# A change to a kernel

A Trainium2 kernel in raw Bass. Each change is traced through the code before it is run; then its result is given, and at the end why.

## The inputs

From the reference program:

~~~python
kernel_name = 'mk_early_fusion_d1_tok_img1024_r4_b84700'
~~~

The reference program's inputs, by name, type and shape:

~~~text
x: float32 [32, 3, 96, 96]
txt: float32 [32, 32, 256]
L0_tok_W: float32 [256, 768]
L0_tok_b: float32 [256]
L0_tok_class_token: float32 [1, 1, 256]
L0_tok_pos_embedding: float32 [1, 37, 256]
L0_attn_wq_lat: float32 [256, 64]
L0_attn_wk_lat: float32 [256, 64]
L0_attn_wv_lat: float32 [256, 64]
L0_attn_wq_heads: float32 [64, 256]
L0_attn_wk_heads: float32 [64, 256]
L0_attn_wv_heads: float32 [64, 256]
L0_attn_w_proj: float32 [256, 256]
L0_attn_b_proj: float32 [256]
L0_ffn_ln_g: float32 [256]
L0_ffn_ln_b: float32 [256]
L0_ffn_bn_g: float32 [256]
L0_ffn_bn_b: float32 [256]
L0_ffn_bn_mean: float32 [256]
L0_ffn_bn_var: float32 [256]
L0_ffn_Wr: float32 [256, 8]
L0_ffn_br: float32 [8]
L0_ffn_W_down: float32 [8, 256, 64]
L0_ffn_b_down: float32 [8, 64]
L0_ffn_W_up: float32 [8, 64, 256]
L0_ffn_b_up: float32 [8, 256]
~~~

## The kernel

This version passes the check below. Parts that the changes do not touch are left out, as marked.

~~~python
from contextlib import ExitStack
import numpy as np
import concourse.bass as bass
from concourse import mybir
ALU = mybir.AluOpType
ACT = mybir.ActivationFunctionType
F32 = mybir.dt.float32
BF16 = mybir.dt.bfloat16
I32 = mybir.dt.int32
U32 = mybir.dt.uint32
AX_X = mybir.AxisListType.X
ds = bass.ds
P = 128
B = 32
NPATCH, NTXT = 36, 32
T = 1 + NPATCH + NTXT
TP = T + 1
C = 256
KC = C // P
KX = 3 * 16 * 16 // P
RT = 4
NPT, NTT = NPATCH // RT, NTXT // RT
# ... lines 23 to 52 stand in the diff
        h0c = sb("h0c", [B, C])
        xT = sb("xT", [P, KC, B * TP])
# ... lines 55 to 61 stand in the diff
        wlqv = sb("wlqv", [P, KC, P])
        wlk = sb("wlk", [P, KC, P])
        whq = sb("whq", [LAT, C])
        whk = sb("whk", [LAT, C])
        whv = sb("whv", [P, C])
        latqv = sb("latqv", [P, GN])
        latk = sb("latk", [P, GN])
        wp = sb("wp", [P, KC, C])
        bp = sb("bp", [P, C])
        tokb = sb("tokb", [P, C])
# ... lines 72 to 81 left out
        wsel = sb("wsel", [P, G, WPK])
        hid = sb("hid", [HID + 1, G, T])
        xh = sb("xh", [P, 3, 2, C])
        xhc = sb("xhc", [B, C])
        st = sb("st", [P, 3, 2, 6])
        mv = sb("mv", [P, 3, 2, 2])
        sd = sb("sd", [P, 3, 2])
        rs = sb("rs", [P, 3, 2])
        ytile = sb("ytile", [P, 2, KC, P])
        h1 = sb("h1", [P, 2, C])
        zh = sb("zh", [P, 2, C])
        area = sb("area", [P, KX * C + 3 * KX * P + NPT * C])
# ... lines 94 to 107 stand in the diff
        ntop = sb("ntop", [B, 1])
        ex = sb("ex", [B, EXPERTS])
        exs = sb("exs", [B, 1])
        exr = sb("exr", [B, 1])
        pr = sb("pr", [B, EXPERTS])
        ptop = sb("ptop", [B, 8])
        pidx = sb("pidx", [B, 8], U32)
        gate_col = sb("gate_col", [B, P])
        idx_col = sb("idx_col", [B, 1])
        gate = sb("gate", [P, B])
        idx = sb("idx", [1, B], I32)
# ... lines 119 to 128 stand in the diff
        cls_dve, cls_sqrt, cls_x, bn_dve = sem("cls_dve"), sem("cls_sqrt"), sem("cls_x"), sem("bn_dve")
# ... lines 130 to 145 stand in the diff
            def load_patch(j, t):
                sp.dma_start(xin[:, t, :, :], patches[j, :, :, :]).then_inc(l_x[t], 16)
            load_patch(0, 0)
            sp.dma_start(wt[:, KX // 2:KX, :], wtok[:, KX // 2:KX, :]).then_inc(l_wt, 16)
            load_patch(1, 1)
            load_patch(2, 2)
            sp.dma_start(tokb[:, :], tok_b).then_inc(l_tokb, 16)
            sp.dma_start(posb, pos_rows).then_inc(l_pos, 16)
            for j in range(3, NPT):
                sp.wait_ge(patch_mm, j - 2)
                load_patch(j, j % 3)
            sp.dma_start(wall[:, :, :], experts).then_inc(l_wall, 16)
            with sp.Fori(0, NG) as i:
                sp.wait_ge(out_done, i * G + G)
                sp.dma_start(out[ds(i, 1), :, :].rearrange("o p n -> (o p) n"),
                             oT[:, ds(i, 1), :, :].rearrange("p o k n -> p (o k n)")).then_inc(stored, 16)
            sp.wait_ge(stored, 16 * NG)
        @block.gpsimd
        def _(pool):
            pool.memset(ident[:, :], 0.0).then_inc(consts, 1)
            pool.memset(ident_bf[:, :], 0.0).then_inc(consts, 1)
            pool.memset(head_of_row[:, :], 1.0).then_inc(consts, 1)
            pool.memset(seq_of_row[:, :], 1.0).then_inc(consts, 1)
# ... lines 169 to 175 stand in the diff
                pool.affine_select(out=m[:, :], in_=m[:, :], compare_op=ALU.is_ge, fill=0.0, base=0,
                                   pattern=[[-per, cnt]], channel_multiplier=1).then_inc(consts, 1)
                pool.wait_ge(consts, IDENTITIES + 1 + 2 * n)
                pool.affine_select(out=m[:, :], in_=m[:, :], compare_op=ALU.is_ge, fill=0.0, base=per - 1,
                                   pattern=[[per, cnt]], channel_multiplier=-1).then_inc(consts, 1)
            pad = xT[:, :, :].rearrange("p k (b t) -> p k b t", t=TP)[:, :, :, T:TP]
            pool.memset(pad, 0.0).then_inc(consts, 1)
            pool.wait_ge(l_pos, 16)
# ... lines 184 to 218 stand in the diff
                                 y4[:, :, :, ds(1 + j * RT, RT)]).then_inc(ytile_cp, 1)
            pool.wait_ge(yT_cp, B)
            gather_ytile(0, 0)
            gather_ytile(1, 1)
            with pool.Fori(1, NT // 2) as i:
                for t in range(2):
                    pool.wait_ge(proj_mm, i * 2 + t)
                    gather_ytile(i * 2 + t, t)
            pool.wait_ge(proj_mm, NT)
            gather_ytile(NT - 1, 0)
            pool.wait_ge(l_wall, 16)
            pool.wait_ge(r_dve, 11)
            def pick(b, t):
                e = pool.value_load(idx[0:1, ds(b, 1)], min_val=0, max_val=EXPERTS - 1)
                pool.tensor_copy(wsel[:, t:t + 1, :], wall[:, ds(e, 1), :]).then_inc(wsel_cp, 1)
            for t in range(G):
                pick(t, t)
            with pool.Fori(1, NG) as i:
                for t in range(G):
                    pool.wait_ge(up_mm, i * G + t - G + 1)
                    pick(i * G + t, t)
        @block.scalar
        def _(act):
            act.dma_start(wt[:, 0:KX // 2, :], wtok[:, 0:KX // 2, :]).then_inc(l_wt, 16)
            act.dma_start(h0c[:, :], cls_tok).then_inc(l_cls, 16)
            act.dma_start(xhc[:, :], pos_cls).then_inc(l_cls, 16)
            act.dma_start(colp[:, :, :], cols).then_inc(l_cols, 16)
# ... lines 246 to 252 stand in the diff
            act.dma_start(whk[:, :], w_heads_k).then_inc(l_wattn, 16)
            act.dma_start(whv[LAT:P, :], w_heads_v).then_inc(l_wattn, 16)
            act.dma_start(wp[:, :, :], w_proj).then_inc(l_wproj, 16)
            act.dma_start(bp[:, :], b_proj).then_inc(l_wproj, 16)
            x4 = xT[:, :, :].rearrange("p k (b t) -> p k b t", t=TP)
            act.wait_ge(consts, FILLED)
            act.wait_ge(bn_dve, 1)
            act.activation(bn_tmp[:, :], bn_scale[:, :], ACT.Sqrt).then_inc(cls_sqrt, 1)
            act.wait_ge(cls_dve, 3)
            act.activation(sd[0:B, 0, 0:1], mv[0:B, 0, 0, 1:2], ACT.Sqrt, bias=eps_col[0:B, :]).then_inc(cls_sqrt, 1)
            act.wait_ge(xpose_a, 1)
            act.copy(x4[:, :, :, 0:1].rearrange("p k b o -> p k (b o)"),
                     ps[:, 6, 0:KC * B].rearrange("p (k b) -> p k b", k=KC)).then_inc(xT_done, 1)
            def evac_tiles(j, t, with_txt=True):
                act.wait_ge(xpose_a, j + 2)
                for u, at in ((0, 1), (1, 1 + NPATCH)):
                    if u and not with_txt:
                        continue
                    last = act.copy(
                        x4[:, :, :, j * RT + at:(j + 1) * RT + at],
# ... lines 273 to 278 left out
            for j in range(NPT):
                deviations(j, j % 3)
                if j:
                    evac_tiles(j - 1, (j - 1) % 3)
            evac_tiles(NPT - 1, (NPT - 1) % 3, with_txt=False)
            def latqv_out(g, first=False):
                act.wait_ge(latqv_mm, g + 1)
                if not first:
                    act.wait_ge(q_mm, g)
# ... lines 288 to 328 stand in the diff
            r4 = h1T[:, :, :].rearrange("p k (b t) -> p k b t", t=TP)
            def deviation_c(n, s, rows):
                act.wait_ge(aggr_c, n + 1)
                act.activation(sd[0:rows, s, 0:1], mv[0:rows, s, 0, 1:2], ACT.Sqrt, bias=eps2_col[0:rows, :],
                               scale=1.0 + EPS).then_inc(sqrt_c, 1)
            def evac_c(n, s, at, cnt):
                act.wait_ge(xpose_c, n + 1)
                for k in range(KC):
                    act.activation(z4[:, k, :, ds(at, cnt)],
# ... lines 338 to 340 left out
                src = ps[:, 6 + s, 0:KC * B * cnt].rearrange("p (k b s) -> p k b s", k=KC, s=cnt)
                if cnt == 1:
                    act.copy(r4[:, :, :, 0], src[:, :, :, 0]).then_inc(h1T_cp, 1)
                else:
                    act.copy(r4[:, :, :, ds(at, cnt)], src).then_inc(h1T_cp, 1)
# ... lines 346 to 348 left out
            with act.Fori(0, (NT - 3) // 2) as i:
# ... lines 350 to 357 left out
            act.activation(ex[:, :], lg[:, :], ACT.Exp, bias=ntop[:, :], accum_out=exs[:, :]).then_inc(r_act, 1)
            act.wait_ge(hid_ones, 1)
            def relu(b, t, first=False):
                act.wait_ge(down_mm, b + 1)
                if not first:
                    act.wait_ge(up_mm, b - G + 1)
                act.activation(hid[0:HID, t, :], ps[0:HID, t % 2, 0:T], ACT.Relu,
                               bias=wsel[0:HID, t, WPK - 1:WPK]).then_inc(relu_done, 1)
            for t in range(G):
                relu(t, t, first=True)
            with act.Fori(1, NG) as i:
                for t in range(G):
                    relu(i * G + t, t)
        @block.tensor
        def _(pe):
            pe.wait_ge(consts, IDENTITIES)
            pe.wait_ge(cls_x, 1)
            for k in range(KC):
                last = nc.tensor.transpose(ps[:, 6, k * B:(k + 1) * B], xhc[:, k * P:(k + 1) * P],
                                           ident[0:B, 0:B])
            last.then_inc(xpose_a, 1)
            def products(j, t, turn, first=False):
# ... lines 380 to 382 left out
                for k in range(KX):
                    last = nc.tensor.matmul(ps[:, t, 0:C], xin[:, t, k, :], wt[:, k, :], start=(k == 0),
                                            stop=(k == KX - 1))
                last.then_inc(patch_mm, 1)
            def transposes(j, t, first=False, with_txt=True):
# ... lines 388 to 390 left out
                for u in range(2 if with_txt else 1):
                    for k in range(KC):
                        c = (2 * u + k) * P
                        last = nc.tensor.transpose(ps[:, 3 + t, c:c + P], xh[:, t, u, k * P:(k + 1) * P],
                                                   ident[:, :])
                last.then_inc(xpose_a, 1)
            pe.wait_ge(l_wt, 32)
            for j in range(NPT):
# ... lines 399 to 401 left out
            transposes(NPT - 1, (NPT - 1) % 3, with_txt=False)
            def latents(g, first=False):
                cols_ = ds(g * GN, GN)
# ... lines 405 to 416 left out
            def heads(g, first=False):
                pe.wait_ge(latqv_cp, g + 1)
                for u in range(2):
                    if not first:
                        pe.wait_ge((v_cpd, v_cpa)[u], g)
                    for w in range(2):
                        s = 2 * u + w
                        last = nc.tensor.matmul(ps[0:TP, 6 + u, w * C:(w + 1) * C],
                                                latqv[LAT:P, s * TP:(s + 1) * TP], whv[LAT:P, :],
                                                start=True, stop=True)
                    last.then_inc(v_mm, 1)
                if not first:
                    pe.wait_ge(q_cp, g)
# ... lines 430 to 434 left out
                if not first:
                    pe.wait_ge(k_cp, g)
# ... lines 437 to 439 left out
                last.then_inc(k_mm, 1)
            pe.wait_ge(l_wattn, 16 * 5)
            pe.wait_ge(xT_done, NPT + 1)
            pe.wait_ge(consts, PADDING)
            latents(0, first=True)
            latents(1)
            heads(0, first=True)
            with pe.Fori(1, NG - 1) as i:
# ... lines 448 to 524 stand in the diff
                if not cls:
                    pe.wait_ge(ytile_cp, n)
                for k in range(KC):
                    lhsT = y4[:, k, :, 0] if cls else ytile[:, 1 - s, k, :]
                    last = nc.tensor.matmul(ps[0:rows, s, 0:C], lhsT, wp[:, k, :], start=(k == 0),
                                            stop=(k == KC - 1))
                last.then_inc(proj_mm, 1)
            def ln2_out(n, s, cls=False, end=False):
                rows = B if cls else P
                pe.wait_ge(zh_done, n + 1)
                for k in range(KC):
                    nc.tensor.transpose(ps[:, 2 + s, k * rows:(k + 1) * rows], zh[0:rows, s, k * P:(k + 1) * P],
                                        ident[0:rows, 0:rows])
                for k in range(KC):
                    nc.tensor.transpose(ps[:, 6 + s, k * rows:(k + 1) * rows], h1[0:rows, s, k * P:(k + 1) * P],
                                        ident[0:rows, 0:rows])
                for k in range(KC):
                    last = nc.tensor.matmul(ps[:, 4 + k, 0:B], zh[0:rows, s, k * P:(k + 1) * P],
                                            ident[0:B, 0:B] if cls else seq_of_row[:, :], start=cls, stop=end,
                                            skip_group_check=True)
                last.then_inc(xpose_c, 1)
            pe.wait_ge(yT_cp, B)
            pe.wait_ge(l_wproj, 32)
# ... lines 548 to 558 left out
            with pe.Fori(1, (NT - 3) // 2) as i:
# ... lines 560 to 564 left out
            ln2_out(NT, NT % 2, end=True)
# ... lines 566 to 571 left out
            nc.tensor.matmul(ps[:, 4, 0:B], gate_col[:, :], ident[0:B, 0:B], start=True, stop=True)
            nc.tensor.matmul(ps[0:1, 5, 0:B], idx_col[:, :], ident[0:B, 0:B], start=True, stop=True)\
                .then_inc(r_bcast, 1)
            def down(b, t):
                for k in range(KC):
                    last = nc.tensor.matmul(ps[0:HID, t % 2, 0:T], wsel[:, t, k * HID:(k + 1) * HID],
                                            zT[:, k, ds(b * TP, T)], start=(k == 0), stop=(k == KC - 1))
# ... lines 579 to 585 left out
            def ffn_step(b, t, first=False, end=False):
                if not end:
# ... lines 588 to 592 left out
                if not end:
                    down(b + 2, (t + 2) % G)
# ... lines 595 to 598 left out
            for b in range(G):
                ffn_step(b, b, first=(b < 2))
            with pe.Fori(1, NG - 1) as i:
                for t in range(G):
                    ffn_step(i * G + t, t)
            for b in range(B - G, B):
                ffn_step(b, b % G, end=(b + 2 >= B))
        @block.vector
        def _(dve):
            nc.vector.memset(hid[HID:HID + 1, :, :], 1.0).then_inc(hid_ones, 1)
            dve.wait_ge(l_cols, 48)
            nc.vector.tensor_scalar(bn_scale[:, :], colp[:, 5, :], EPS, None, ALU.add).then_inc(bn_dve, 1)
            dve.wait_ge(cls_sqrt, 1)
            nc.vector.reciprocal(bn_scale[:, :], bn_tmp[:, :]).then_inc(bn_dve, 1)
            dve.wait_ge(bn_dve, 2)
            nc.vector.tensor_tensor(bn_scale[:, :], bn_scale[:, :], colp[:, 2, :], ALU.mult).then_inc(bn_dve, 1)
            nc.vector.tensor_tensor(zs_shift[:, :], colp[:, 1, :], colp[:, 4, :], ALU.subtract).then_inc(bn_dve, 1)
            dve.wait_ge(bn_dve, 4)
            nc.vector.scalar_tensor_tensor(zs_scale[:, :], bn_scale[:, :], 1.0 / T, colp[:, 0, :], ALU.mult,
                                           ALU.mult).then_inc(bn_dve, 1)
            nc.vector.tensor_tensor(bn_tmp[:, :], zs_shift[:, :], bn_scale[:, :], ALU.mult).then_inc(bn_dve, 1)
# ... lines 620 to 628 left out
            nc.vector.reciprocal(rs[0:B, 0, 0:1], sd[0:B, 0, 0:1]).then_inc(cls_dve, 1)
            dve.wait_ge(cls_dve, 4)
            nc.vector.tensor_scalar(xhc[:, :], h0c[:, :], mv[0:B, 0, 0, 0:1], rs[0:B, 0, 0:1], ALU.subtract,
                                    ALU.mult).then_inc(cls_x, 1)
            def ln1(j, t, first=False, with_txt=True):
                nu = 2 if with_txt else 1
                if with_txt:
                    nc.vector.bn_stats(st[:, t, 1, :], h0[:, j + NPT, :])
                dve.wait_ge(patch_mm, j + 1)
                nc.vector.tensor_tensor(h0[:, j, :], ps[:, t, 0:C], posb[:, j, :], ALU.add).then_inc(h_added, 1)
# ... lines 639 to 645 left out
                nc.vector.reciprocal(rs[:, t, 0:nu], sd[:, t, 0:nu]).then_inc(recip_a, 1)
# ... lines 647 to 649 left out
                for u in range(nu):
                    last = nc.vector.tensor_scalar(xh[:, t, u, :], h0[:, j + u * NPT, :], mv[:, t, u, 0:1], rs[:, t, u:u + 1],
                                                   ALU.subtract, ALU.mult)
                last.then_inc(norm_a, 1)
            dve.wait_ge(cls_x, 1)
            dve.wait_ge(l_txt, 16)
            dve.wait_ge(posb_done, 1)
            for j in range(NPT):
                ln1(j, j % 3, first=(j < 3), with_txt=(j < NTT))
            def latk_out(g, first=False):
                dve.wait_ge(latk_mm, g + 1)
                if not first:
                    dve.wait_ge(k_mm, g)
# ... lines 663 to 719 stand in the diff
                dve.wait_ge(proj_mm, n + 1)
                nc.vector.tensor_tensor(h1[0:rows, s, :], ps[0:rows, s, 0:C], old, ALU.add).then_inc(h1_done, 1)
            def take_stats(n, s, rows=P):
                dve.wait_ge(h1_done, n + 1)
                nc.vector.bn_stats(st[0:rows, s, 0, :], h1[0:rows, s, :]).then_inc(stats_c, 1)
            def merge_stats(s, rows=P):
                nc.vector.bn_aggr(mv[0:rows, s, 0, :], st[0:rows, s, 0, :]).then_inc(aggr_c, 1)
            def invert(n, s, rows=P):
                dve.wait_ge(sqrt_c, n + 1)
                nc.vector.reciprocal(rs[0:rows, s, 0:1], sd[0:rows, s, 0:1]).then_inc(recip_c, 1)
            def standardise(n, s, rows=P):
                dve.wait_ge(recip_c, n + 1)
                nc.vector.tensor_scalar(zh[0:rows, s, :], h1[0:rows, s, :], mv[0:rows, s, 0, 0:1],
                                        rs[0:rows, s, 0:1], ALU.subtract, ALU.mult).then_inc(zh_done, 1)
# ... lines 734 to 746 left out
            with dve.Fori(0, (NT - 3) // 2) as i:
# ... lines 748 to 757 left out
            for k in range(KC):
                last = nc.vector.tensor_scalar(zbn[:, k, :], ps[:, 4 + k, 0:B], zs_scale[:, k:k + 1],
                                               zs_shift[:, k:k + 1], ALU.mult, ALU.add)
# ... lines 761 to 766 left out
            nc.vector.tensor_scalar(ntop[:, :], top[:, 0:1], -1.0, None, ALU.mult).then_inc(r_dve, 1)
            dve.wait_ge(r_act, 1)
            nc.vector.reciprocal(exr[:, :], exs[:, :]).then_inc(r_dve, 1)
            dve.wait_ge(r_dve, 5)
            nc.vector.tensor_scalar(pr[:, :], ex[:, :], exr[:, 0:1], None, ALU.mult).then_inc(r_dve, 1)
# ... lines 772 to 777 left out
            nc.vector.tensor_copy(gate_col[:, :], ptop[:, 0:1].to_broadcast([B, P])).then_inc(r_dve, 1)
# ... lines 779 to 781 left out
            def finish(b, g, t):
                dve.wait_ge(up_mm, b + 1)
                nc.vector.scalar_tensor_tensor(
                    oT[:, ds(g, 1), :, t * T:(t + 1) * T].rearrange("p o k n -> p (o k) n"),
                    ps[:, 2 + t % 2, 0:KC * T].rearrange("p (k n) -> p k n", k=KC), gate[:, ds(b, 1)],
                    h1T[:, :, ds(b * TP, T)], ALU.mult, ALU.add).then_inc(out_done, 1)
            dve.wait_ge(h1T_cp, NT + 1)
            dve.wait_ge(r_dve, 12)
            with dve.Fori(0, NG) as i:
                for t in range(G):
                    finish(i * G + t, i, t)
_OUT = (NG, P, KC * G * T)
def kernel(**inputs):
    import concourse.bacc as bacc
    from concourse.bass_utils import run_bass_kernel_spmd as run
    a = {k: np.asarray(v) for k, v in inputs.items()}
    con = np.ascontiguousarray
    x = a["x"].reshape(B, 3, 6, 16, 6, 16).transpose(0, 2, 4, 1, 3, 5).reshape(B, NPT, RT, KX, P)
    patches = x.transpose(1, 4, 3, 0, 2).reshape(NPT, P, KX, P)
    tiled = lambda w: w.reshape(-1, P, w.shape[-1]).transpose(1, 0, 2)
    pos = a["L0_tok_pos_embedding"][0]
    pos_rows = np.broadcast_to(pos[1:1 + NPATCH].reshape(NPT, RT, C).transpose(1, 0, 2), (B, RT, NPT, C))
    rows = lambda r, n: np.broadcast_to(r.reshape(1, -1), (n, r.size))
    col = lambda r: r.reshape(KC, P).T
    up_ = np.zeros((EXPERTS, P, C), np.float32)
    up_[:, 0:HID] = a["L0_ffn_W_up"]
    up_[:, HID] = a["L0_ffn_b_up"]
# ... lines 809 to 818 stand in the diff
        pos_rows=pos_rows.reshape(P, NPT, C), tok_b=rows(a["L0_tok_b"], P),
        cls_tok=rows(a["L0_tok_class_token"], B), pos_cls=rows(pos[0], B),
        w_lat_qv=tiled(np.concatenate([a["L0_attn_wq_lat"], a["L0_attn_wv_lat"]], 1)),
        w_lat_k=tiled(np.concatenate([a["L0_attn_wk_lat"]] * 2, 1)), w_heads_q=a["L0_attn_wq_heads"], w_heads_k=a["L0_attn_wk_heads"],
# ... lines 823 to 830 stand in the diff
    out = nc.dram_tensor("out_rows", _OUT, F32, kind="ExternalOutput").ap()
    early_fusion(nc, *args, out)
    r = run(nc, [arrays], core_ids=[0])
    got = np.asarray(r.results[0]["out_rows"])
    got = got.reshape(NG, P, KC, G, T).transpose(0, 3, 4, 2, 1)
    return con(got.reshape(B, T, C))
~~~

## The check

Each version is built for the chip and then run in the instruction-level simulator with its race detector on. The run must end, and the outputs must be finite and agree with the reference within bounds. A version can fail by a data race, a semaphore race, a deadlock, NaN or inf, wrong values, a read of memory that it has not written, or a refusal by the build. The simulator fills memory that was never written with NaN and refuses most reads of bytes that still belong to an earlier tile. The race detector takes semaphore waits and drains, with what follows from them, as order. Queue order serves between TensorE's matmuls and transposes, except in the row-tile case below; on another engine it does not order a compute instruction's write after an earlier compute instruction's read, whatever the distance. It also counts as data races, when nothing orders them, two engines on one PSUM bank and 32-partition quadrant, reads included; two matmuls from different row tiles of one tiling mode into one bank and quadrant; and two Pool instructions in which different Q7 cores both read or both write the same 16 partitions, the cores being counted from each operand's start partition. A wait on an engine's compute instruction covers its earlier compute instructions. Most reads of SBUF or PSUM bytes last written under another tensor's name are refused, padding included.

## Change 1, to the kernel above

~~~diff
--- before.py
+++ after.py
@@ -23,30 +23,26 @@
 NT = NPT + NTT
 HEADS, HD, LAT = 16, 16, 64
 HH = P // HD
-QB, NQ = 14, TP // 14
-ROWS = HH * QB
+HQ = 4
+HC = HQ * TP
+VS = P // HQ
 G = 4
 GN = G * TP
 NG = B // G
 EXPERTS, HID = 8, 64
-VW = HD + 1
 EPS = 1e-5
 NEG = -1e30
 WPK = KC * HID + C + 1
-def width(i):
-    return QB * (i + 1)
-def offset(i):
-    return QB * i * (i + 1)
 def early_fusion(nc, patches, wtok, txt, pos_rows, tok_b, cls_tok, pos_cls, w_lat_qv, w_lat_k, w_heads_q,
-                 w_heads_k, w_heads_v, w_proj, b_proj, cols, w_router, b_router, experts, causal, out):
+                 w_heads_k, w_heads_v, w_proj, b_proj, cols, w_router, b_router, experts, out):
     with ExitStack() as ctx:
         def sb(name, shape, dt=F32):
             return ctx.enter_context(nc.sbuf_tensor(name, shape, dt))
         def sem(name):
             return ctx.enter_context(nc.semaphore(name))
         ident = sb("ident", [P, P])
-        ident_bf = sb("ident_bf", [ROWS, ROWS], BF16)
-        mask = sb("mask", [ROWS, offset(NQ)], BF16)
+        ident_bf = sb("ident_bf", [TP, TP], BF16)
+        mask = sb("mask", [TP, HQ, TP], BF16)
         head_of_row = sb("head_of_row", [P, HH])
         seq_of_row = sb("seq_of_row", [P, B])
         h0 = sb("h0", [P, NT, C])
@@ -55,7 +51,7 @@
         qT = sb("qT", [P, KC, B * TP])
         kT = sb("kT", [P, KC, B * TP])
         yT = sb("yT", [P, KC, B * TP])
-        v = sb("v", [TP, B, HEADS, VW])
+        v = sb("v", [TP, B, C])
         zT, h1T = xT, qT
         oT = kT[:, :, :].rearrange("p k n -> p (k n)")[:, 0:NG * KC * G * T]\
             .rearrange("p (g k n) -> p g k n", g=NG, k=KC)
@@ -94,14 +90,23 @@
         wt = area[:, 0:KX * C].rearrange("p (k n) -> p k n", k=KX)
         xin = area[:, KX * C:KX * C + 3 * KX * P].rearrange("p (s k n) -> p s k n", s=3, k=KX)
         posb = area[:, KX * C + 3 * KX * P:].rearrange("p (j n) -> p j n", j=NPT)
-        n_q, n_d, n_p = 2 * HEADS * TP, 2 * 2 * NQ * TP, 2 * HEADS * TP
-        qblk = area[:, 0:n_q].rearrange("p (s f i h q) -> p s f i h q", s=2, f=2, i=NQ, h=HH)
-        dif = area[0:ROWS, n_q:n_q + n_d].rearrange("p (s f i n) -> p s f i n", s=2, f=2, i=NQ)
-        prob = area[0:TP, n_q + n_d:n_q + n_d + n_p].rearrange("p (s h n) -> p s h n", s=2, h=HEADS)
-        maskf = h1[0:ROWS, :, :].rearrange("p s n -> p (s n)")[:, 0:offset(NQ)]
-        mx = sb("mx", [ROWS, 2, NQ, 2])
-        rc = sb("rc", [TP, 2, HEADS])
-        yn = sb("yn", [TP, 2, C])
+        at = 0
+        def piece(rows, dims):
+            nonlocal at
+            n = int(np.prod(dims))
+            flat = area[0:rows, at:at + n]
+            at += n
+            names = " ".join("abcd"[:len(dims)])
+            return flat.rearrange(f"p ({names}) -> p {names}", **dict(zip("abcd", dims)))
+        kblk = piece(P, (KC, 2, HQ, TP))
+        dif = piece(TP, (KC, 2, HQ, TP))
+        prob = piece(TP, (KC, 2, HQ, TP))
+        qs = piece(P, (2, KC, TP))
+        vs = piece(TP, (2, HEADS, VS))
+        yraw = piece(P, (KC, 2, TP))
+        mx = sb("mx", [TP, KC, 2, HQ])
+        rc = sb("rc", [TP, HEADS])
+        yn = sb("yn", [TP, C])
         zbn = sb("zbn", [P, KC, B])
         lg = sb("lg", [B, EXPERTS])
         top = sb("top", [B, 8])
@@ -119,10 +124,9 @@
         ps = ctx.enter_context(nc.psum_tensor("ps", [P, 8, 512], F32))
         l_wt, l_txt, l_pos, l_tokb, l_cls = (sem(n) for n in ("l_wt", "l_txt", "l_pos", "l_tokb", "l_cls"))
         l_x = [sem(f"l_x{t}") for t in range(3)]
-        l_wattn, l_wproj, l_cols, l_wall, l_mask = (sem(n) for n in
-                                                    ("l_wattn", "l_wproj", "l_cols", "l_wall", "l_mask"))
+        l_wattn, l_wproj, l_cols, l_wall = (sem(n) for n in ("l_wattn", "l_wproj", "l_cols", "l_wall"))
         consts, posb_done, bproj_done = sem("consts"), sem("posb_done"), sem("bproj_done")
-        mask_done, dif_init, hid_ones = sem("mask_done"), sem("dif_init"), sem("hid_ones")
+        mask_done, vs_ones, hid_ones = sem("mask_done"), sem("vs_ones"), sem("hid_ones")
         patch_mm, h_added, stats_a, aggr_a, sqrt_a, recip_a, norm_a, xpose_a, xT_done = (
             sem(n) for n in ("patch_mm", "h_added", "stats_a", "aggr_a", "sqrt_a", "recip_a", "norm_a",
                              "xpose_a", "xT_done"))
@@ -130,16 +134,18 @@
         latqv_mm, latk_mm, latqv_cp, latk_cp, v_mm, q_mm, k_mm, q_cp, k_cp, v_cpa, v_cpd = (
             sem(n) for n in ("latqv_mm", "latk_mm", "latqv_cp", "latk_cp", "v_mm", "q_mm", "k_mm", "q_cp",
                              "k_cp", "v_cpa", "v_cpd"))
-        qblk_done, score_mm, max_done, sub_done, prob_xp, exp_done, pv_mm, rec_done, ynorm, yT_xp, yT_cp = (
-            sem(n) for n in ("qblk_done", "score_mm", "max_done", "sub_done", "prob_xp", "exp_done", "pv_mm",
-                             "rec_done", "ynorm", "yT_xp", "yT_cp"))
+        qs_done, kblk_done, vs_done, score_mm, max_done, sub_done, prob_xp, exp_done = (
+            sem(n) for n in ("qs_done", "kblk_done", "vs_done", "score_mm", "max_done", "sub_done",
+                             "prob_xp", "exp_done"))
+        pv_mm, yraw_cp, yraw_xp, rec_done, ynorm, yT_xp, yT_cp = (
+            sem(n) for n in ("pv_mm", "yraw_cp", "yraw_xp", "rec_done", "ynorm", "yT_xp", "yT_cp"))
         ytile_cp, proj_mm, h1_done, stats_c, aggr_c, sqrt_c, recip_c, zh_done, xpose_c, zT_cp, h1T_cp = (
             sem(n) for n in ("ytile_cp", "proj_mm", "h1_done", "stats_c", "aggr_c", "sqrt_c", "recip_c",
                              "zh_done", "xpose_c", "zT_cp", "h1T_cp"))
         r_dve, r_act, r_logit, r_bcast = sem("r_dve"), sem("r_act"), sem("r_logit"), sem("r_bcast")
         wsel_cp, down_mm, relu_done, up_mm, out_done, stored = (
             sem(n) for n in ("wsel_cp", "down_mm", "relu_done", "up_mm", "out_done", "stored"))
-        FILLED, IDENTITIES, PADDING, V_ONES = 6, 8, 13, 14
+        FILLED, IDENTITIES, PADDING = 6, 8, 13
         block = ctx.enter_context(nc.Block())
         @block.sync
         def _(sp):
@@ -169,7 +175,7 @@
             pool.memset(eps_col[:, :], EPS).then_inc(consts, 1)
             pool.memset(eps2_col[:, :], EPS * EPS).then_inc(consts, 1)
             pool.wait_ge(consts, FILLED)
-            for m, n in ((ident, P), (ident_bf, ROWS)):
+            for m, n in ((ident, P), (ident_bf, TP)):
                 pool.affine_select(out=m[:, :], in_=m[:, :], compare_op=ALU.not_equal, fill=1.0, base=0,
                                    pattern=[[-1, n]], channel_multiplier=1).then_inc(consts, 1)
             for n, (m, per, cnt) in enumerate(((head_of_row, HD, HH), (seq_of_row, RT, B))):
@@ -184,35 +190,57 @@
             pool.wait_ge(l_tokb, 16)
             pool.tensor_tensor(posb, posb, tokb[:, :].unsqueeze(1).to_broadcast([P, NPT, C]), ALU.add)\
                 .then_inc(posb_done, 1)
-            pool.memset(v[:, :, :, :], 1.0).then_inc(consts, 1)
-            pool.wait_ge(l_mask, 16)
-            pool.tensor_copy(mask[:, :], maskf).then_inc(mask_done, 1)
+            pool.memset(mask[:, :, :], 0.0).then_inc(mask_done, 1)
+            pool.wait_ge(mask_done, 1)
+            pool.affine_select(out=mask[:, :, :], in_=mask[:, :, :], compare_op=ALU.is_ge, fill=NEG, base=0,
+                               pattern=[[0, HQ], [-1, TP]], channel_multiplier=1).then_inc(mask_done, 1)
             pool.wait_ge(norm_a, NPT)
             pool.wait_ge(cls_x, 1)
             pool.wait_ge(l_wproj, 16 * 2)
-            pool.memset(dif, NEG).then_inc(dif_init, 1)
+            pool.memset(vs, 1.0).then_inc(vs_ones, 1)
             pool.tensor_tensor(h0[:, :, :], h0[:, :, :], bp[:, :].unsqueeze(1).to_broadcast([P, NT, C]),
                                ALU.add).then_inc(bproj_done, 1)
             pool.tensor_tensor(h0c[:, :], h0c[:, :], bp[0:B, :], ALU.add).then_inc(bproj_done, 1)
-            def build_qblk(b, t, first=False):
-                if not first:
-                    pool.wait_ge(score_mm, b - 1)
-                for f in range(2):
-                    last = pool.tensor_tensor(
-                        qblk[:, t, f, :, :, :],
-                        qT[:, f, ds(b * TP, TP)].rearrange("p (i q) -> p i q", q=QB).unsqueeze(2)
-                        .to_broadcast([P, NQ, HH, QB]),
-                        head_of_row[:, :].unsqueeze(1).unsqueeze(3).to_broadcast([P, NQ, HH, QB]), ALU.mult)
-                last.then_inc(qblk_done, 1)
+            def take_queries(b, t, first=False):
+                if not first:
+                    pool.wait_ge(score_mm, b * 2 - 2)
+                pool.tensor_copy(qs[:, t, :, :], qT[:, :, ds(b * TP, TP)]).then_inc(qs_done, 1)
+            def build_kblk(b, f, first=False):
+                if not first:
+                    pool.wait_ge(score_mm, b * 2 + f - 1)
+                pool.tensor_tensor(
+                    kblk[:, f, :, :, :].rearrange("p c h k -> p (c h) k"),
+                    kT[:, f, ds(b * TP, TP)].unsqueeze(1).to_broadcast([P, HH, TP]),
+                    head_of_row[:, :].unsqueeze(2).to_broadcast([P, HH, TP]), ALU.mult).then_inc(kblk_done, 1)
+            def take_values(b, t, first=False):
+                if not first:
+                    pool.wait_ge(pv_mm, b * 2 - 2)
+                pool.tensor_copy(vs[:, t, :, 0:HD],
+                                 v[:, ds(b, 1), :].rearrange("p o (h d) -> p (o h) d", d=HD))\
+                    .then_inc(vs_done, 1)
             pool.wait_ge(patch_mm, NPT)
-            pool.wait_ge(consts, V_ONES)
             pool.wait_ge(q_cp, 1)
-            build_qblk(0, 0, first=True)
-            build_qblk(1, 1, first=True)
+            pool.wait_ge(k_cp, 1)
+            take_queries(0, 0, first=True)
+            take_queries(1, 1, first=True)
+            build_kblk(0, 0, first=True)
+            build_kblk(0, 1, first=True)
             pool.wait_ge(q_cp, NG)
+            pool.wait_ge(k_cp, NG)
+            pool.wait_ge(v_cpa, NG)
+            pool.wait_ge(v_cpd, NG)
+            pool.wait_ge(vs_ones, 1)
+            take_values(0, 0, first=True)
+            build_kblk(1, 0)
+            build_kblk(1, 1)
+            take_values(1, 1, first=True)
             with pool.Fori(1, B // 2) as i:
                 for t in range(2):
-                    build_qblk(i * 2 + t, t)
+                    b = i * 2 + t
+                    take_queries(b, t)
+                    build_kblk(b, 0)
+                    build_kblk(b, 1)
+                    take_values(b, t)
             y4 = yT[:, :, :].rearrange("p k (b t) -> p k b t", t=TP)
             def gather_ytile(j, slot):
                 pool.tensor_copy(ytile[:, slot, :, :].rearrange("p k (b s) -> p k b s", s=RT),
@@ -246,7 +274,6 @@
             act.dma_start(wr[:, :, :], w_router).then_inc(l_cols, 16)
             act.dma_start(br[:, :], b_router).then_inc(l_cols, 16)
             act.dma_start(h0[:, NPT:NT, :], txt).then_inc(l_txt, 16)
-            act.dma_start(maskf, causal).then_inc(l_mask, 16)
             act.dma_start(wlqv[:, :, :], w_lat_qv).then_inc(l_wattn, 16)
             act.dma_start(wlk[:, :, :], w_lat_k).then_inc(l_wattn, 16)
             act.dma_start(whq[:, :], w_heads_q).then_inc(l_wattn, 16)
@@ -288,41 +315,57 @@
                 act.copy(latqv[:, :], ps[:, 0, 0:GN]).then_inc(latqv_cp, 1)
             def qv_out(g):
                 act.wait_ge(v_mm, g * 2 + 2)
-                act.copy(v[:, ds(g * G + 2, 2), :, 0:HD],
-                         ps[0:TP, 7, :].rearrange("p (b h d) -> p b h d", b=2, h=HEADS)).then_inc(v_cpa, 1)
+                act.copy(v[:, ds(g * G + 2, 2), :],
+                         ps[0:TP, 7, :].rearrange("p (b n) -> p b n", b=2)).then_inc(v_cpa, 1)
                 act.wait_ge(q_mm, g + 1)
                 act.activation(qT[:, :, ds(g * GN, GN)], ps[:, 2:4, 0:GN], ACT.Copy,
                                scale=float(HD) ** -0.5).then_inc(q_cp, 1)
-            act.wait_ge(consts, V_ONES)
             latqv_out(0, first=True)
             with act.Fori(0, NG - 1) as i:
                 act.wait_ge(v_mm, i * 2 + 2)
-                act.copy(v[:, ds(i * G + 2, 2), :, 0:HD],
-                         ps[0:TP, 7, :].rearrange("p (b h d) -> p b h d", b=2, h=HEADS)).then_inc(v_cpa, 1)
+                act.copy(v[:, ds(i * G + 2, 2), :],
+                         ps[0:TP, 7, :].rearrange("p (b n) -> p b n", b=2)).then_inc(v_cpa, 1)
                 latqv_out(i + 1)
                 act.wait_ge(q_mm, i + 1)
                 act.activation(qT[:, :, ds(i * GN, GN)], ps[:, 2:4, 0:GN], ACT.Copy,
                                scale=float(HD) ** -0.5).then_inc(q_cp, 1)
             qv_out(NG - 1)
+            def exps(b, f, first=False):
+                n = b * 2 + f
+                if not first:
+                    act.wait_ge(pv_mm, n - 1)
+                for c in range(2):
+                    act.wait_ge(prob_xp, n * 2 + c + 1)
+                    act.activation(prob[:, f, c, :, :].rearrange("p h n -> p (h n)"), ps[0:TP, 4 + c, 0:HC],
+                                   ACT.Exp).then_inc(exp_done, 1)
+            def yraw_out(b, f, first=False):
+                n = b * 2 + f
+                act.wait_ge(pv_mm, n + 1)
+                if not first:
+                    act.wait_ge(yraw_xp, n - 1)
+                act.copy(yraw[:, f, :, :].rearrange("p c n -> p (c n)"),
+                         ps[:, 6, f * 2 * TP:(f + 1) * 2 * TP]).then_inc(yraw_cp, 1)
             def yT_out(b):
                 act.wait_ge(yT_xp, b + 1)
-                act.copy(yT[:, :, ds(b * TP, TP)], ps[:, 7, 0:KC * TP].rearrange("p (k n) -> p k n", k=KC))\
-                    .then_inc(yT_cp, 1)
-            def exps(b, t, first=False):
-                if not first:
-                    act.wait_ge(pv_mm, b - 1)
-                for k in range(3):
-                    act.wait_ge(prob_xp, b * 3 + k + 1)
-                    ni = min(2, NQ - 2 * k)
-                    src = ps[0:TP, 2 + k, 0:ni * 2 * ROWS].rearrange("p (i h q) -> p i h q", i=ni, q=QB)
-                    dst = prob[:, t, :, 2 * k * QB:(2 * k + ni) * QB].rearrange("p h (i q) -> p i h q", q=QB)
-                    act.activation(dst, src, ACT.Exp).then_inc(exp_done, 1)
+                act.copy(yT[:, :, ds(b * TP, TP)],
+                         ps[:, 6, HC:HC + KC * TP].rearrange("p (k n) -> p k n", k=KC)).then_inc(yT_cp, 1)
+            act.wait_ge(patch_mm, NPT)
             exps(0, 0, first=True)
-            exps(1, 1, first=True)
+            exps(0, 1, first=True)
+            yraw_out(0, 0, first=True)
+            exps(1, 0)
+            yraw_out(0, 1, first=True)
+            exps(1, 1)
+            yraw_out(1, 0)
             with act.Fori(1, B // 2) as i:
                 for t in range(2):
-                    yT_out(i * 2 + t - 2)
-                    exps(i * 2 + t, t)
+                    b = i * 2 + t
+                    exps(b, 0)
+                    yraw_out(b - 1, 1)
+                    yT_out(b - 2)
+                    exps(b, 1)
+                    yraw_out(b, 0)
+            yraw_out(B - 1, 1)
             yT_out(B - 2)
             yT_out(B - 1)
             z4 = zT[:, :, :].rearrange("p k (b t) -> p k b t", t=TP)
@@ -448,77 +491,99 @@
                 latents(i + 1)
                 heads(i)
             heads(NG - 1)
-            def scores(b, t, first=False):
-                pe.wait_ge(qblk_done, b + 1)
-                if not first:
-                    pe.wait_ge(sub_done, b - 1)
-                bank = ps[0:ROWS, t, :]
-                nc.tensor.matmul(bank[:, 0:offset(NQ)], ident_bf[:, :], mask[:, :], start=True, stop=False,
-                                 skip_group_check=True)
-                for i in range(NQ):
-                    for f in range(2):
-                        c, w = offset(i) + f * width(i), width(i)
-                        last = nc.tensor.matmul(bank[:, c:c + w], qblk[:, t, f, i, :, :].rearrange("p h q -> p (h q)"),
-                                                kT[:, f, ds(b * TP, w)], start=False,
-                                                stop=(i == NQ - 1 and f == 1), skip_group_check=True)
+            def scores(b, f, t, first=False):
+                n = b * 2 + f
+                if f == 0:
+                    pe.wait_ge(qs_done, b + 1)
+                pe.wait_ge(kblk_done, n + 1)
+                if not first:
+                    pe.wait_ge(sub_done, n - 1)
+                for c in range(2):
+                    bank = ps[0:TP, 2 * f + c, 0:HC]
+                    nc.tensor.matmul(bank, ident_bf[:, :], mask[:, :, :].rearrange("p h k -> p (h k)"),
+                                     start=True, stop=False)
+                    last = nc.tensor.matmul(bank, qs[:, t, f, :],
+                                            kblk[:, f, c, :, :].rearrange("p h k -> p (h k)"), start=False,
+                                            stop=True)
                 last.then_inc(score_mm, 1)
-            def prob_transposes(b, t, first=False):
-                pe.wait_ge(sub_done, b + 1)
-                for k in range(3):
+            def prob_transposes(b, f, first=False):
+                n = b * 2 + f
+                pe.wait_ge(sub_done, n + 1)
+                for c in range(2):
                     if not first:
-                        pe.wait_ge(exp_done, b * 3 - 2 + k)
-                    for n, i in enumerate(range(2 * k, min(2 * k + 2, NQ))):
-                        for f in range(2):
-                            c = (2 * n + f) * ROWS
-                            last = nc.tensor.transpose(ps[0:TP, 2 + k, c:c + ROWS], dif[:, t, f, i, :],
-                                                       ident[0:ROWS, 0:ROWS])
+                        pe.wait_ge(exp_done, n * 2 - 1 + c)
+                    for h in range(HQ):
+                        last = nc.tensor.transpose(ps[0:TP, 4 + c, h * TP:(h + 1) * TP], dif[:, f, c, h, :],
+                                                   ident[0:TP, 0:TP])
                     last.then_inc(prob_xp, 1)
-            def weighted_values(b, t, first=False):
-                pe.wait_ge(exp_done, b * 3 + 3)
-                if not first:
-                    pe.wait_ge(ynorm, b - 1)
-                for h in range(HEADS):
-                    last = nc.tensor.matmul(ps[0:TP, 5 + t, h * VW:(h + 1) * VW], prob[:, t, h, :],
-                                            v[:, ds(b, 1), h, :].rearrange("p o d -> p (o d)"),
-                                            start=True, stop=True)
+            def weighted_values(b, f, t, first=False, after_y=False):
+                n = b * 2 + f
+                pe.wait_ge(exp_done, n * 2 + 2)
+                if f == 0:
+                    pe.wait_ge(vs_done, b + 1)
+                if not first:
+                    pe.wait_ge(yraw_cp, n)
+                if after_y:
+                    pe.wait_ge(yT_cp, b - 1)
+                for c in range(2):
+                    for h in range(HQ):
+                        last = nc.tensor.matmul(ps[h * VS:(h + 1) * VS, 6, (2 * f + c) * TP:(2 * f + c + 1) * TP],
+                                                vs[:, t, f * HH + c * HQ + h, :], prob[:, f, c, h, :],
+                                                start=True, stop=True, tile_position=(0, h * VS),
+                                                skip_group_check=True)
                 last.then_inc(pv_mm, 1)
-            def y_transposes(b, t, first=False):
+            def yraw_transposes(b, f, first=False):
+                n = b * 2 + f
+                pe.wait_ge(yraw_cp, n + 1)
+                if not first:
+                    pe.wait_ge(ynorm, b)
+                for c in range(2):
+                    at = (2 * f + c) * P
+                    last = nc.tensor.transpose(ps[0:TP, 7, at:at + P], yraw[:, f, c, :], ident[:, :])
+                last.then_inc(yraw_xp, 1)
+            def y_transposes(b, last=False):
                 pe.wait_ge(ynorm, b + 1)
-                if not first:
-                    pe.wait_ge(yT_cp, b)
-                for k in range(KC):
-                    last = nc.tensor.transpose(ps[:, 7, k * TP:(k + 1) * TP], yn[:, t, k * P:(k + 1) * P],
-                                               ident[0:TP, 0:TP])
-                last.then_inc(yT_xp, 1)
-            pe.wait_ge(mask_done, 1)
+                pe.wait_ge(yraw_cp, b * 2 + (2 if last else 4))
+                for k in range(KC):
+                    done = nc.tensor.transpose(ps[:, 6, HC + k * TP:HC + (k + 1) * TP],
+                                               yn[:, k * P:(k + 1) * P], ident[0:TP, 0:TP])
+                done.then_inc(yT_xp, 1)
+            def attend(b, t, end=False):
+                early = b if isinstance(b, int) else 4
+                scores(b, 1, t, first=(early == 0))
+                prob_transposes(b, 0, first=(early == 0))
+                if early > 0:
+                    weighted_values(b - 1, 1, 1 - t, first=(early == 1))
+                    yraw_transposes(b - 1, 0, first=(early == 1))
+                if not end:
+                    scores(b + 1, 0, 1 - t)
+                if early > 1:
+                    y_transposes(b - 2)
+                prob_transposes(b, 1)
+                weighted_values(b, 0, t, first=(early == 0), after_y=(early > 1))
+                if early > 0:
+                    yraw_transposes(b - 1, 1, first=(early == 1))
+            pe.wait_ge(mask_done, 2)
             pe.wait_ge(latqv_cp, NG)
             pe.wait_ge(latk_cp, NG)
+            scores(0, 0, 0, first=True)
+            pe.wait_ge(q_cp, NG)
             pe.wait_ge(k_cp, NG)
-            scores(0, 0, first=True)
-            scores(1, 1, first=True)
-            pe.wait_ge(q_cp, NG)
             pe.wait_ge(v_cpa, NG)
             pe.wait_ge(v_cpd, NG)
-            prob_transposes(0, 0, first=True)
-            scores(2, 0)
-            prob_transposes(1, 1)
-            weighted_values(0, 0, first=True)
-            def attend(b, t, end=False):
-                if not end:
-                    scores(b + 1, 1 - t)
-                y_transposes(b - 2, t, first=isinstance(b, int) and b == 2)
-                prob_transposes(b, t)
-                weighted_values(b - 1, 1 - t, first=isinstance(b, int) and b == 2)
-            for b in range(2, 4):
+            for b in range(4):
                 attend(b, b % 2)
             with pe.Fori(2, B // 2 - 1) as i:
                 for t in range(2):
                     attend(i * 2 + t, t)
             for b in range(B - 2, B):
                 attend(b, b % 2, end=(b + 1 == B))
-            y_transposes(B - 2, 0)
-            weighted_values(B - 1, 1)
-            y_transposes(B - 1, 1)
+            weighted_values(B - 1, 1, 1)
+            yraw_transposes(B - 1, 0)
+            y_transposes(B - 2)
+            yraw_transposes(B - 1, 1)
+            pe.wait_ge(yT_cp, B - 1)
+            y_transposes(B - 1, last=True)
             y4 = yT[:, :, :].rearrange("p k (b t) -> p k b t", t=TP)
             def project(n, s, cls=False):
                 rows = B if cls else P
@@ -663,57 +728,51 @@
                 nc.vector.tensor_copy(latk[0:LAT, :], ps[0:LAT, 1, 0:GN]).then_inc(latk_cp, 1)
             def kv_out(g):
                 dve.wait_ge(v_mm, g * 2 + 1)
-                nc.vector.tensor_copy(v[:, ds(g * G, 2), :, 0:HD],
-                                      ps[0:TP, 6, :].rearrange("p (b h d) -> p b h d", b=2, h=HEADS))\
+                nc.vector.tensor_copy(v[:, ds(g * G, 2), :],
+                                      ps[0:TP, 6, :].rearrange("p (b n) -> p b n", b=2))\
                     .then_inc(v_cpd, 1)
                 dve.wait_ge(k_mm, g + 1)
                 nc.vector.tensor_copy(kT[:, :, ds(g * GN, GN)], ps[:, 4:6, 0:GN]).then_inc(k_cp, 1)
-            dve.wait_ge(consts, V_ONES)
             latk_out(0, first=True)
             with dve.Fori(0, NG - 1) as i:
                 kv_out(i)
                 latk_out(i + 1)
             kv_out(NG - 1)
-            def shift(b, t, first=False):
-                dve.wait_ge(score_mm, b + 1)
-                def block(i):
-                    return ps[0:ROWS, t, offset(i):offset(i + 1)].rearrange("p (f w) -> p f w", f=2)
-                for i in range(NQ):
-                    last = nc.vector.tensor_reduce(mx[:, t, i, :], block(i), AX_X, ALU.max)
-                last.then_inc(max_done, 1)
-                dve.wait_ge(max_done, b + 1)
-                if not first:
-                    dve.wait_ge(prob_xp, b * 3 - 3)
-                for i in range(NQ):
-                    w = width(i)
-                    last = nc.vector.tensor_tensor(dif[:, t, :, i, 0:w], block(i),
-                                                   mx[:, t, i, :].unsqueeze(2).to_broadcast([ROWS, 2, w]),
-                                                   ALU.subtract)
-                last.then_inc(sub_done, 1)
-            def normalise(b, t, first=False):
-                dve.wait_ge(pv_mm, b + 1)
-                o = ps[0:TP, 5 + t, 0:HEADS * VW].rearrange("p (h d) -> p h d", d=VW)
-                nc.vector.reciprocal(rc[:, t, :], o[:, :, HD]).then_inc(rec_done, 1)
+            def shift(b, f, first=False):
+                n = b * 2 + f
+                scores_ = ps[0:TP, 2 * f:2 * f + 2, 0:HC].rearrange("p c (h k) -> p c h k", k=TP)
+                dve.wait_ge(score_mm, n + 1)
+                nc.vector.tensor_reduce(mx[:, f, :, :], scores_, AX_X, ALU.max).then_inc(max_done, 1)
+                dve.wait_ge(max_done, n + 1)
+                if not first:
+                    dve.wait_ge(prob_xp, n * 2 - 2)
+                nc.vector.tensor_tensor(dif[:, f, :, :, :], scores_,
+                                        mx[:, f, :, :].unsqueeze(3).to_broadcast([TP, 2, HQ, TP]),
+                                        ALU.subtract).then_inc(sub_done, 1)
+            def normalise(b, first=False):
+                o = ps[0:TP, 7, :].rearrange("p (h d) -> p h d", d=VS)
+                dve.wait_ge(yraw_xp, b * 2 + 2)
+                nc.vector.reciprocal(rc[:, :], o[:, :, HD]).then_inc(rec_done, 1)
                 dve.wait_ge(rec_done, b + 1)
                 if not first:
-                    dve.wait_ge(yT_xp, b - 1)
-                nc.vector.tensor_tensor(yn[:, t, :].rearrange("p (h d) -> p h d", d=HD), o[:, :, 0:HD],
-                                        rc[:, t, :].unsqueeze(2).to_broadcast([TP, HEADS, HD]), ALU.mult)\
+                    dve.wait_ge(yT_xp, b)
+                nc.vector.tensor_tensor(yn[:, :].rearrange("p (h d) -> p h d", d=HD), o[:, :, 0:HD],
+                                        rc[:, :].unsqueeze(2).to_broadcast([TP, HEADS, HD]), ALU.mult)\
                     .then_inc(ynorm, 1)
-            dve.wait_ge(dif_init, 1)
-            shift(0, 0, first=True)
-            shift(1, 1, first=True)
-            shift(2, 0)
-            normalise(0, 0, first=True)
-            shift(3, 1)
-            normalise(1, 1, first=True)
-            with dve.Fori(1, B // 2 - 1) as i:
+            dve.wait_ge(patch_mm, NPT)
+            for b in range(4):
+                shift(b, 0, first=(b == 0))
+                if b > 1:
+                    normalise(b - 2, first=(b == 2))
+                shift(b, 1, first=(b == 0))
+            with dve.Fori(2, B // 2) as i:
                 for t in range(2):
                     b = i * 2 + t
-                    shift(b + 2, t)
-                    normalise(b, t)
-            normalise(B - 2, 0)
-            normalise(B - 1, 1)
+                    shift(b, 0)
+                    normalise(b - 2)
+                    shift(b, 1)
+            normalise(B - 2)
+            normalise(B - 1)
             def add_residual(n, s, j, cls=False):
                 rows = B if cls else P
                 old = h0c[:, :] if cls else h0[:, ds(j, 1), :].rearrange("p o n -> p (o n)")
@@ -809,10 +868,6 @@
     bd = np.zeros((EXPERTS, P, 1), np.float32)
     bd[:, 0:HID, 0] = a["L0_ffn_b_down"]
     down_ = a["L0_ffn_W_down"].reshape(EXPERTS, KC, P, HID).transpose(0, 2, 1, 3).reshape(EXPERTS, P, KC * HID)
-    causal = np.zeros((HH, QB, offset(NQ)), np.float32)
-    for i in range(NQ):
-        late = np.arange(width(i))[None, :] > i * QB + np.arange(QB)[:, None]
-        causal[:, :, offset(i):offset(i + 1)] = np.tile(np.where(late, np.float32(NEG), np.float32(0)), (1, 2))
     arrays = dict(
         patches=patches, wtok=tiled(a["L0_tok_W"].T),
         txt=a["txt"].reshape(B, NTT, RT, C).transpose(0, 2, 1, 3).reshape(P, NTT, C),
@@ -823,8 +878,7 @@
         w_heads_v=a["L0_attn_wv_heads"], w_proj=tiled(a["L0_attn_w_proj"]), b_proj=rows(a["L0_attn_b_proj"], P),
         cols=np.stack([col(a["L0_ffn_" + n]) for n in ("ln_g", "ln_b", "bn_g", "bn_b", "bn_mean", "bn_var")], 1),
         w_router=tiled(a["L0_ffn_Wr"]), b_router=rows(a["L0_ffn_br"], B),
-        experts=np.concatenate([down_, up_, bd], 2).transpose(1, 0, 2),
-        causal=causal.reshape(ROWS, offset(NQ)))
+        experts=np.concatenate([down_, up_, bd], 2).transpose(1, 0, 2))
     nc = bacc.Bacc("TRN2", target_bir_lowering=False, num_devices=1)
     arrays = {f"in_{k}": con(v) for k, v in arrays.items()}
     args = [nc.dram_tensor(k, v.shape, F32, kind="ExternalInput").ap() for k, v in arrays.items()]
~~~

### Trace

**Step 1. Hunks in order.**
- Constants: HQ=4, HC=280, VS=32. `ident_bf` is [70,70], `mask` is [70,4,70], and the `causal` argument is gone.
- `v` loses its ones column and becomes [70,32,256].
- `area` is cut by `piece` into kblk, dif, prob, qs, vs and yraw. `mx`, `rc` and `yn` are reshaped.
- Semaphores: `l_mask`, `dif_init` and `qblk_done` go. `vs_ones`, `qs_done`, `kblk_done`, `vs_done`, `yraw_cp` and `yraw_xp` arrive.
- Pool: the mask is made by `affine_select`, and three builders are added.
- ACT: v evacuation, `exps`, `yraw_out`, `yT_out` on bank 6.
- PE: scores in banks 0-3, probability transposes in banks 4-5, PV and y in bank 6, yraw transposes in bank 7.
- DVE: `shift` and `normalise` per (b, f). Host: `causal` is removed.

**Step 2. Does `area` hold the pieces, and are its old contents free?** Its width is 1536+2304+2304=6144 floats. The pieces are 1120+1120+1120+280+1024+280=4944, so they fit. kblk lies over `wt`, dif over `wt`/`xin`, prob and qs over `xin`, vs (3640-4664) over `xin` and `posb`, yraw over `posb`. Pool's `memset(vs, 1.0)` follows `pool.wait_ge(norm_a, NPT)`, which covers DVE's posb additions and, through `patch_mm`, the matmuls. Pool, ACT and DVE each have `wait_ge(patch_mm, NPT)` before kblk/qs, prob and dif. ACT's yraw write follows `pv_mm`, whose PE chain includes `vs_done` and thus Pool's norm_a wait. No old reader remains.

**Step 3. Are the vs bytes written before use?** The memset fills all 32 columns and `take_values` overwrites 0:16 after `vs_ones`. Columns 16-31 stay 1.0, so output row 16 of each head is the sum that `o[:, :, HD]` reads. Every row of the 32 is written, so `yraw` has no unwritten partition.

**Step 4. Mask and removed waits.** `mask` value is base + partition − key ≥ 0, else NEG, which is causal for query rows. The second write waits on `mask_done` 1, and PE waits on 2. The V_ONES waits guarded a memset of `v` that no longer exists. `dif_init` guarded a fill; now all of `dif` is written by `shift`.

**Step 5. Operands.** Score matmuls have K=128, M=70 and N=280, within one bank of 512 floats. PV matmuls have K=70, M=32, N=70, output at partitions 32h with `tile_position=(0, h*VS)`; the column position matches the output start, and all four use one row tile. Each has `start=True, stop=True`, so cleared bits harm no sum. `shift` takes one PSUM input, as does `normalise`. Pool touches only SBUF. Nothing printed shows a refusal.

**Step 6. Scores and transposes.** With n=2b+f, `scores` waits `sub_done >= n-1`, which is shift n−2 on the same bank pair: n=2 needs 1, n=63 needs 62. `prob_transposes` waits `exp_done >= 2n-1+c`, which is exp (n−1, c) on the same bank. At n=1 that is 1 and 2. `shift` waits `prob_xp >= 2n-2` before rewriting `dif[f]`, which is transposes n−2. kblk is rebuilt after `score_mm >= 2b+f-1`, the score that read the same half. These close, first, middle and last trips alike.

**Step 7. Bank 6: can PE write it while ACT reads?** `yraw_out(n)` reads bank 6 after `pv_mm >= n+1`. The next PV write, n+1, must therefore wait for that copy; the intended line is `pe.wait_ge(yraw_cp, n)` under `if not first`.
PE's order from the start is:
- scores(0,0), scores(0,1), prob_transposes(0,0), scores(1,0), prob_transposes(0,1), weighted_values(0,0, first=True).
- attend(1): scores(1,1), prob_transposes(1,0), `weighted_values(b - 1, 1, 1 - t, first=(early == 1))`, which is weighted_values(0,1, first=True).

The second PV therefore has n=1 and skips `yraw_cp >= 1`. Its only remaining wait is `exp_done >= 4`.

**Step 8. Does another wait supply that order?** ACT runs exps(0,0), exps(0,1), `yraw_out(0, 0, first=True)`, exps(1,0). exp_done reaches 4 at the end of exps(0,1), before yraw_out(0,0), so it does not cover the copy. Other waits of PE between the two PV groups:
- scores(1,1): `kblk_done >= 4`, from Pool after `score_mm >= 2`; `sub_done >= 2`.
- prob_transposes(1,0): `sub_done >= 3`, from DVE after `score_mm` and `prob_xp >= 2`; `exp_done >= 3` and 4.

None passes through ACT's copy. The first PE wait on `yraw_cp` is in yraw_transposes(0,0), after the write. So PE writes bank 6 columns 140-280 on all four quadrants while ACT may read columns 0-140 of the same bank and quadrants. The disjoint columns do not help: the Trainium skill's PSUM page says that an access by two engines to one bank and quadrant collides, whatever the address, and that the chip neither arbitrates nor stalls.

**Step 9. Later PV groups.** weighted_values(1,0) has first=False and waits `yraw_cp >= 2`; (1,1) waits 3. From attend(2), `after_y` adds `yT_cp >= b-1`, before any further PV in the bank; y_transposes(0) waits `yraw_cp >= 4`, meaning the copies through (1,1). At the tail, weighted_values(31,1) waits 63 and y_transposes(31) waits 64 plus `yT_cp` 31. Only the second PV group is exposed.

**Step 10. Deadlock.** y_transposes(0) needs `yraw_cp` 4, which needs weighted_values(1,1), issued earlier in attend(2). ACT's path to it is exps(2,0), whose transposes are earlier still. normalise(0) needs `yraw_xp` 2, given at the end of attend(1). At the end, yraw_transposes(31,0) needs `ynorm` 31, and normalise(30) needs `yraw_xp` 62, already given. There is no cycle.

**Step 11. Bank 7.** yraw_transposes(1,0) waits `ynorm` 1 and rewrites after normalise(0). `yn` is rewritten after `yT_xp >= b`. Both are ordered.

**Step 12. Forecast.** No printed line points to a refused build or a hang. The unordered pair in steps 7-8 exists on every schedule, since a happens-before detector does not need the two to coincide. The forecast is a data race on PSUM bank 6, between weighted_values(0,1) on TensorE and yraw_out(0,0) on ScalarE.

Verdict before the run: it fails with a data race (chance of passing: 5 in 100).

### Result

The version failed with a data race.

~~~text
PsumBankConflict: PSUM bank conflict (core 0): PE WRITE(ps) and the earlier Activation READ(ps) both use PSUM bank 6, partitions 0-31, and nothing orders them: the earlier instruction is Activation instruction #72 and engine PE is only synchronized with Activation instructions through #71.
Prior Instruction I-556 : ACT TensorCopy wait:S[pv_mm]>=1 out=[dt.float32@area_set+4664:[[6144, 128], [1, 140]]] in=[dt.float32@ps_set+3072:[[4096, 128], [1, 140]]]  update:S[yraw_cp]++1
Current Instruction I-1091 :  PE Matmult wait:S[exp_done]>=4 out=[dt.float32@ps_set+3212:[[4096, 32], [1, 70]]] in=[dt.float32@area_set+2800:[[6144, 70], [1, 70]], dt.float32@area_set+3896:[[6144, 70], [1, 32]]] start_tensor_calc=True stop_tensor_calc=True tile_size=(128, 32) tile_position=(0, 0) 
  Fil
~~~

## Trying a fix

Steps 7 and 8 found this fault. Activation instruction #72, I-556, is `yraw_out(0, 0)` on `ps` bank 6; the PE Matmult I-1091 is `weighted_values(0, 1)`, waiting only on `exp_done` 4, which covers Activation through #71. It needs the skipped wait for `yraw_cp` 1.

~~~diff
--- before.py
+++ after.py
@@ -554,5 +554,5 @@
                 prob_transposes(b, 0, first=(early == 0))
                 if early > 0:
-                    weighted_values(b - 1, 1, 1 - t, first=(early == 1))
+                    weighted_values(b - 1, 1, 1 - t)
                     yraw_transposes(b - 1, 0, first=(early == 1))
                 if not end:
~~~

With `first` left False, the group with n=1 waits for `yraw_cp` 1, which only the copy of (0,0) supplies. That copy needs the PV group (0,0) and the transposes of (0,1), both issued earlier in `attend(0)`, so no cycle arises. The other waits on banks 6 and 7 close through the tail when recounted. What remains is a second fault that the early stop hid, for instance in values. Chance of passing: 88 in 100.

The patched version passed the check.

The pass confirms that the wait for `yraw_cp` 1 closes the race and that the later waits neither hang nor race in the simulator; the patched version was not run on a chip. It cures the fault and keeps the whole change. No second fault showed in that run. The printed code shows no other place that needs the same mending.

## Why change 1 failed

The deciding rule comes from the check and the Trainium skill's PSUM page: two engines on one bank and 32-partition quadrant conflict unless something orders them, whatever the columns.

Before the change, PV outputs alternated between banks 5 and 6 through `5 + t`, so the first two groups each met a bank that no earlier PV group had used, and could rightly skip the wait for `ynorm`. The change put all PV groups into one bank and kept a skip for the second.

On a chip the result would be harmed if the two accesses overlap in time: that page reports `PSUM_COLLISION` with wrong data for the colliding reader. Whether they overlap there is not run.

The trace in hindsight. Steps 7 and 8 decided it, and the failing run and the pass after that one edit bear them out.

Step 5 has one false piece: "Score matmuls have K=128, M=70 and N=280". This holds for the `qs` matmul only; the mask matmul before it contracts over the 70 partitions of `ident_bf` and `mask`. Its finding does not depend on this. Step 1 also has a false piece: "`shift` and `normalise` per (b, f)" holds for `shift` only, since `normalise(b, first=False)` runs once per b; steps 10 and 11 use it that way.

Step 9's "Only the second PV group is exposed" agrees with the code and with the pass of the patched version. The pass also settles, for the simulator, the doubts over build legality and deadlock. The deciding steps 7 and 8 rest on printed lines; step 2's "No old reader remains" takes it that no left-out line reads `area` later.

To carry over. When several groups share one PSUM bank, judge a "first use" flag that skips a wait by the bank and quadrants, not by each group's own columns. A later group may skip the wait only where something else already orders it before or after the other engine's access to the same bank and quadrants, so check which instruction of the reading engine the remaining waits really cover.
